# Two graph attention layers with layer norm over 8192 nodes

A Trainium2 kernel in raw Bass, and a series of changes to it. Each change is traced through the code, then its result is given.

The 8192 rows are held as 64 tiles of 128, and a first pass handles them in 16 groups of four: the vector engine forms layer-norm statistics, gpsimd raises the variance to the power -0.5, the scalar engine applies norm and ReLU into `h0`, and the tensor engine transposes and projects it through PSUM banks. The projected rows are staged by the scalar engine and stored to a DRAM table by the sync engine. A second, software-pipelined pass packs each adjacency tile, lists its edges, gathers the neighbours' rows by indirect DMA and sums them with attention weights in PSUM, and a third pass gathers and sums again for the cosine-attention layer. Many buffers are doubled by the parity `par`, and counting semaphores order the five engines. A flag selects a general path in place of the third pass.

## The inputs

The reference program's inputs, by name, type and shape:

~~~text
x: float32 [8192, 128]
adj: int32 [8192, 8192]
L0_gnn_W: float32 [128, 128]
L0_gnn_a: float32 [256, 1]
L1_gnn_Wq: float32 [128, 128]
L1_gnn_Wk: float32 [128, 128]
~~~

## The kernel

This version passes the check below. Parts that the changes do not touch are left out, as marked.

~~~python
from contextlib import ExitStack
import numpy as np
import concourse.bass as bass
from concourse import mybir
N = 8192
D = 128
P = 128
T = N // P
ROW = 132
GROUP = 4
CB = 512
NB = N // CB
SEG = 2048
SEGS = N // SEG
WORDS = SEG // 4
HITS = 8
SLOTS = 16
CHUNKS = 5
EDGES = CHUNKS * P
BASE = 64.0
LEAST_SUM = 2.0 ** -40
OWN = 3
TINY = 2.0 ** -100
FIRST = SLOTS
LANE = SLOTS + 3
INFO = SLOTS + 4
XLOADS = 4
CONSTS = 9
LN_EPS = 1e-5
COS_EPS = 1e-4
SLOPE = 0.01
MASKED0 = 1e12
MASKED1 = 9e15
F32 = mybir.dt.float32
I32 = mybir.dt.int32
U32 = mybir.dt.uint32
U8 = mybir.dt.uint8
ALU = mybir.AluOpType
ACT = mybir.ActivationFunctionType
AX = mybir.AxisListType
class Chain:
    def __init__(self, engine, done):
        self.engine, self.done, self.count, self.links = engine, done, 0, 0
    def link(self, instruction):
        self.count = self.count + 1
        self.links += 1
        instruction.then_inc(self.done, 1)
        self.engine.wait_ge(self.done, self.count)
        if not isinstance(self.count, int):
            self.engine.nop(nofuse=True)
    def mark(self, instruction):
        self.count = self.count + 1
        self.links += 1
        instruction.then_inc(self.done, 1)
    def need(self, count):
        if not isinstance(count, int) or count:
            self.engine.wait_ge(self.done, count)
            if not isinstance(count, int):
                self.engine.nop(nofuse=True)
    def settle(self):
        self.need(self.count)
    def repeated(self, turn, before, each):
        self.count = turn * each + before
        self.links, self.each = 0, each
def build(nc, x, adj, w0, a0, wq, wk, out):
    ctx = ExitStack()
    with ctx:
        def sb(name, shape, dt=F32):
            return ctx.enter_context(nc.sbuf_tensor(name, shape, dt))
        def sem(name):
            return ctx.enter_context(nc.semaphore(name))
        def dram(name, shape):
            return nc.dram_tensor(name, shape, F32, kind="Internal").ap()
# ... lines 74 to 79 left out
        X = sb("X", [P, T, D])
        H = sb("H", [P, T, D])
# ... lines 82 to 93 left out
        stats = sb("stats", [P, 2, GROUP, 6])
        mv = sb("mv", [P, 2, GROUP, 2])
        ve = sb("ve", [P, 2, GROUP])
        rstd = sb("rstd", [P, 2, GROUP])
        nmr = sb("nmr", [P, 2, GROUP])
        h0 = sb("h0", [P, 2, GROUP, D])
        h0T = sb("h0T", [P, 2, GROUP * D])
# ... lines 101 to 113 left out
        byte_column = sb("byte_column", [P, SEGS, HITS, 4])
        base_bias = sb("base_bias", [P, 1])
        dmax_1 = sb("dmax_1", [P, 1])
        dmax_p = sb("dmax_p", [P, 1])
# ... lines 118 to 143 left out
        G = sb("G", [P, 2, CHUNKS, ROW])
# ... lines 145 to 187 left out
        bank = [ctx.enter_context(nc.psum_tensor(f"bank{i}", [P, 512], F32)) for i in range(8)]
        x_loaded = [sem(f"x_loaded{c}") for c in range(4)]
        w_loaded = sem("w_loaded")
        consts = sem("consts")
        wT_ready = sem("wT_ready")
        wT_copied = sem("wT_copied")
# ... lines 194 to 197 left out
        var_ready = sem("var_ready")
        rstd_ready = sem("rstd_ready")
        nmr_ready = sem("nmr_ready")
        h0_ready = sem("h0_ready")
        h0_turned = sem("h0_turned")
        h0T_ready = sem("h0T_ready")
        h_ready = sem("h_ready")
        h_staged = sem("h_staged")
        d_staged = sem("d_staged")
        stored0 = [sem(f"stored0_{i}") for i in range(2)]
# ... lines 208 to 308 left out
        GROUPS = T // GROUP
        CHUNK = T // 4
        def pairs(eng, first, last, step):
            with eng.Fori(0, (last - first) // 2, 1) as i:
                step(i * 2 + first, first % 2)
                step(i * 2 + (first + 1), (first + 1) % 2)
# ... lines 315 to 356 left out
        def general_gpsimd(pool):
            with pool.Fori(0, T, 1) as t:
                pool.wait_ge(g_ve, t + 1)
                pool.nop(nofuse=True)
                nc.gpsimd.tensor_tensor(rs1[:, 0:1], ve1[:], minus_half[:, 0:1], ALU.pow).then_inc(g_rs, 1)
                pool.wait_ge(g_n2, t + 1)
                pool.nop(nofuse=True)
                nc.gpsimd.tensor_tensor(inv[:], n2[:], minus_half[:, 0:2], ALU.pow).then_inc(g_inv, 1)
        def general_scalar(act):
            for layer in range(2):
                with act.Fori(0, T, 1) as t:
# ... lines 368 to 380 left out
                    if layer == 0:
# ... lines 382 to 385 left out
                        act.nop(nofuse=True)
                        act.wait_ge(nmr_ready, GROUPS + t + 1)
                        act.nop(nofuse=True)
                        nc.scalar.activation(h2[:], X[:, t, :], ACT.Relu, bias=nm1[:, 0:1],
                                             scale=rs1[:, 0:1]).then_inc(g_h2, 1)
        def general_tensor(pe):
            pe.wait_ge(d_staged, GROUPS)
            pe.nop(nofuse=True)
            nc.tensor.transpose(bank[0][0:T, 0:P], dst[:], ident[:]).then_inc(g_dT, 1)
# ... lines 395 to 441 left out
        def general_vector(dve, chain):
# ... lines 443 to 447 left out
            for layer in range(2):
                start = chain.count
                LINKS = (18, 11)[layer]
                with dve.Fori(0, T, 1) as t:
# ... lines 452 to 474 left out
                    link(nc.vector.tensor_scalar(mask, wide_a, 0.0, None, ALU.is_gt))
                    link(nc.vector.tensor_tensor(wide_b, wide_b, mask, ALU.mult))
                    link(nc.vector.tensor_scalar(mask, mask, -1.0, big, ALU.add, ALU.mult))
                    link(nc.vector.tensor_tensor(wide_b, wide_b, mask, ALU.add))
                    nc.vector.tensor_reduce(rmax[:], wide_b, AX.X, ALU.max, negate=True) \
# ... lines 480 to 484 left out
                    with dve.Fori(0, NB, 1) as b:
# ... lines 486 to 494 left out
                        dve.nop(nofuse=True)
                    link(nc.vector.tensor_scalar(acc[:], acc[:], rden[:], None, ALU.mult))
                    if layer == 0:
                        nc.vector.tensor_scalar(row_b[:], acc[:], 0.0, None, ALU.min).then_inc(g_hp, 1)
# ... lines 499 to 510 left out
                        nc.vector.scalar_tensor_tensor(nm1[:, 0:1], mv1[:, 0:1], -1.0, rs1[:, 0:1],
                                                       ALU.mult, ALU.mult).then_inc(nmr_ready, 1)
                        dve.wait_ge(g_h2T, t + 1)
                        dve.nop(nofuse=True)
# ... lines 515 to 518 left out
                        link(nc.vector.tensor_copy(flat, bank[3][:, 0:2 * D]))
                        link(nc.vector.tensor_tensor(row_a[:], qk[:, 0], qk[:, 0], ALU.mult))
                        link(nc.vector.reduce_sum(n2[:, 0:1], row_a[:], AX.X))
                        link(nc.vector.tensor_tensor(row_a[:], qk[:, 1], qk[:, 1], ALU.mult))
                        link(nc.vector.reduce_sum(n2[:, 1:2], row_a[:], AX.X))
                        nc.vector.tensor_scalar(n2[:], n2[:], COS_EPS * COS_EPS, None, ALU.max) \
                            .then_inc(g_n2, 1)
                        dve.wait_ge(g_inv, t + 1)
                        dve.nop(nofuse=True)
                        nc.vector.tensor_scalar(qk[:, 0], qk[:, 0], inv[:, 0:1], None, ALU.mult)
                        nc.vector.tensor_scalar(qk[:, 1], qk[:, 1], inv[:, 1:2], None, ALU.mult) \
                            .then_inc(g_qks, 1)
                        dve.wait_ge(g_qkT, t + 1)
# ... lines 532 to 536 left out
                    else:
                        link(nc.vector.tensor_scalar(acc[:], acc[:], has[:], None, ALU.mult))
                        nc.vector.scalar_tensor_tensor(acc[:], H[:, t, :], hasnt[:], acc[:],
                                                       ALU.mult, ALU.add).then_inc(g_hp, 1)
                        dve.wait_ge(g_hp, T + t + 1)
                        dve.nop(nofuse=True)
# ... lines 543 to 548 left out
                        nc.vector.scalar_tensor_tensor(row_a[:], acc[:], 0.5, X[:, t, :],
                                                       ALU.mult, ALU.add).then_inc(g_out, 1)
                assert chain.links == LINKS, chain.links
                chain.count = start + T * LINKS
        LAGS = 8
        LAGS_B = 4
        DEEP = 4
        def after(eng, semaphore, value):
            if isinstance(value, int):
                if value > 0:
                    eng.wait_ge(semaphore, value)
            else:
                eng.wait_ge(semaphore, value)
                eng.nop(nofuse=True)
# ... lines 563 to 579 left out
        def due(s, lag):
            return not isinstance(s, int) or 0 <= s - lag < T
        def col(tile, t):
            return tile[:, bass.ds(t, 1)]
# ... lines 584 to 592 left out
        GB = wide[:, 0].bitcast(F32)[:, 0:DEEP * CHUNKS * ROW] \
            .rearrange("p (b c r) -> p b c r", b=DEEP, c=CHUNKS)
        def lanes(k):
            return (2, k * (D + 2)) if k < 3 else (4, 0)
        @block.sync
        def _(sp):
            for tile, source in ((w0x[:, 0:D], w0), (wq_sb[:], wq), (wk_sb[:], wk)):
                sp.dma_start(tile, source).then_inc(w_loaded, 16)
            for c in range(2):
                sp.dma_start(a_sb[:, 1 - c:2 - c], a0[c * D:(c + 1) * D, :]).then_inc(w_loaded, 16)
            for c in range(XLOADS):
                sp.dma_start(X[:, c * CHUNK:(c + 1) * CHUNK, :],
                             xv[:, c * CHUNK:(c + 1) * CHUNK, :]).then_inc(x_loaded[c], 16)
            def load_adj(t, par):
                for h in range(2):
                    after(sp, half_packed, 2 * t - 4 + h + 1)
                    sp.dma_start(wide[:, par, h * (N // 2):(h + 1) * (N // 2)],
                                 adjv[t][:, h * (N // 2):(h + 1) * (N // 2)]) \
                        .then_inc(adj_loaded[par][h], 16)
            load_adj(0, 0)
            load_adj(1, 1)
            def store_h(g, par):
                after(sp, h_staged, g + 1)
                sp.dma_start(table0v[:, bass.ds(g * GROUP, GROUP), :], stage[:, par]) \
                    .then_inc(stored0[par], 16)
            pairs(sp, 0, GROUPS, store_h)
            sp.wait_ge(spare_ready, 2)
            sp.dma_start(rows0[0:1, :], spare0[:]).then_inc(spare_stored, 16)
            sp.dma_start(rows1[0:1, :], spare1[:]).then_inc(spare_stored, 16)
            def step(s, par):
                if not isinstance(s, int) or s + 2 < T:
                    load_adj(s + 2, par)
                if due(s, 8):
                    after(sp, row_staged, s - 8 + 1)
                    sp.dma_start(table1t[s - 8], stage[:, par, 0]).then_inc(stored1[par], 16)
            for s in range(8):
                step(s, s % 2)
            with sp.Fori(0, (T - 10) // 2, 1) as i:
                step(i * 2 + 8, 0)
                step(i * 2 + 9, 1)
            for s in range(T - 2, T + LAGS):
                step(s, s % 2)
            for par in range(2):
                sp.wait_ge(stored1[par], 16 * T // 2)
            sp.wait_ge(flag_ready, 1)
            with sp.If(sp.value_load(flag[0:1, 0:1]) != 0):
                sp.wait_ge(u_ready, T)
                general_sync(sp)
            with sp.Else():
                def step_b(s, ph):
                    if due(s, 4):
                        after(sp, b_out, s - 4 + 1)
                        sp.dma_start(outv[s - 4], hp[:, ph % 2]).then_inc(b_stored[ph % 2], 16)
                steps(sp, LAGS_B, step_b, DEEP)
                for par in range(2):
                    sp.wait_ge(b_stored[par], 16 * T // 2)
        @block.gpsimd
        def _(pool):
            nc.gpsimd.memset(ident[:], 0.0).then_inc(consts, 1)
            nc.gpsimd.memset(ones[:], 1.0).then_inc(consts, 1)
            nc.gpsimd.memset(minus_half[:], -0.5).then_inc(consts, 1)
            nc.gpsimd.memset(stage[:], 1.0).then_inc(consts, 1)
            pool.wait_ge(consts, 4)
            nc.gpsimd.affine_select(out=ident[:], in_=ident[:], compare_op=ALU.not_equal, fill=1.0,
                                    base=0, pattern=[[-1, P]], channel_multiplier=1).then_inc(consts, 1)
            nc.gpsimd.memset(h0_sum[:], 0.0).then_inc(h0_added, 1)
            def rsqrt_var(g, par):
                after(pool, var_ready, g + 1)
                after(pool, h0_ready, g - 1)
                nc.gpsimd.tensor_tensor(rstd[:, par], ve[:, par], minus_half[:], ALU.pow) \
                    .then_inc(rstd_ready, 1)
            def add_h0(g, par):
                after(pool, h0_ready, g + 1)
                after(pool, h0_added, g + 1)
                nc.gpsimd.tensor_tensor(h0_sum[:], h0_sum[:], h0[:, par].rearrange("p k d -> p (k d)"),
                                        ALU.add).then_inc(h0_added, 1)
            def both(g, par):
                rsqrt_var(g, par)
                add_h0(g - 2, par)
            rsqrt_var(0, 0)
            rsqrt_var(1, 1)
            pairs(pool, 2, GROUPS, both)
            add_h0(GROUPS - 2, 0)
            add_h0(GROUPS - 1, 1)
            nc.gpsimd.memset(base_bias[:], BASE).then_inc(sp_const, 1)
            nc.gpsimd.affine_select(out=tri[:], in_=ones[:], compare_op=ALU.is_gt, fill=0.0,
                                    base=0, pattern=[[1, P]], channel_multiplier=-1).then_inc(sp_const, 1)
            def iota(tile, pattern, base, multiplier):
                nc.gpsimd.iota(tile, pattern, base=base, channel_multiplier=multiplier,
                               allow_small_or_imprecise_dtypes=True).then_inc(sp_const, 1)
            iota(lane[:], [[1, P]], 0, 0)
            iota(edge_mid[:], [[1, EDGES]], 0, 0)
            iota(edge_no[:], [[P, CHUNKS]], 0, 1)
            iota(slot_no[:], [[1, SLOTS]], 0, 0)
            iota(byte_column[:], [[SEG, SEGS], [0, HITS], [WORDS, 4]], 1, 0)
            for par in range(2):
                iota(row_info[:, par, LANE:LANE + 1], [[0, 1]], 1, 1)
            nc.gpsimd.memset(spare1[:, 0:D + 1], 0.0)
            nc.gpsimd.memset(spare1[:, D + 1:ROW], 1.0).then_inc(spare_ready, 1)
            def gather(buffer, ph, par, table, chunks, sems):
                for c in chunks:
                    nc.gpsimd.indirect_dma_start(
                        out=buffer[:, ph, c, :], out_offset=None, in_=table,
                        in_offset=bass.IndirectOffsetOnAxis(ap=gather_at[:, par, c:c + 1], axis=0)) \
                        .then_inc(sems[ph], 16)
            def step(s, par):
                odd = 1 - par
                if isinstance(s, int) and s == 4:
                    pool.wait_ge(spare_stored, 32)
                    for p in range(2):
                        pool.wait_ge(stored0[p], 16 * GROUPS // 2)
                if due(s, 4):
                    after(pool, listed, s - 4 + 1)
                    after(pool, collected, s - 6 + 1)
                    gather(G, par, par, rows0, (0, 1), gathered)
                if due(s, 7):
                    after(pool, v_ready, s - 7 + 1)
                    nc.gpsimd.tensor_tensor(rs1[:, odd:odd + 1], ve1[:], minus_half[:, 0:1], ALU.pow) \
                        .then_inc(r_ready, 1)
                if due(s, 4):
                    gather(G, par, par, rows0, (2,), gathered)
                if due(s, 5):
                    after(pool, weight_ready, s - 5 + 1)
                    after(pool, rows_copied, s - 5 + 1)
                    after(pool, collected, s - 7 + 1)
                    for c in range(OWN, CHUNKS):
                        last = nc.gpsimd.tensor_scalar(
                            collect[:, odd, c], lane[:], rows_now[:, odd, c - OWN:c - OWN + 1],
                            weight[:, odd, c:c + 1], ALU.is_equal, ALU.mult)
                    last.then_inc(pool_collected, 1)
                if due(s, 4):
                    gather(G, par, par, rows0, (3, 4), gathered)
                if due(s, 8):
                    after(pool, norms_kept, s - 8 + 1)
                    nc.gpsimd.tensor_tensor(invs[:, par], n2s[:, par], minus_half[:, 0:2],
                                            ALU.pow).then_inc(inv_ready, 1)
            steps(pool, LAGS, step)
# ... lines 730 to 735 left out
                def step_b(s, ph):
                    if due(s, 1):
                        after(pool, b_at, s - 1 + 1)
                        after(pool, b_sum, s - 5 + 1)
                        gather(GB, (ph - 1) % DEEP, (ph - 1) % 2, rows1, range(CHUNKS), b_gathered)
                steps(pool, LAGS_B, step_b, DEEP)
        @block.scalar
        def _(act):
            def norm_relu(g, par):
                after(act, nmr_ready, g + 1)
                after(act, h0_turned, g - 1)
                after(act, h0_added, g)
                for k in range(GROUP):
                    last = nc.scalar.activation(h0[:, par, k], X[:, g * GROUP + k, :], ACT.Relu,
                                                bias=nmr[:, par, k:k + 1], scale=rstd[:, par, k:k + 1])
                last.then_inc(h0_ready, 1)
            def stage_h(g, par):
                after(act, h_ready, g + 1)
                after(act, sources_kept, g - 1)
                after(act, stored0[par], 8 * (g - par))
                nc.scalar.activation(stage[:, par, 0:3, 0:D + 1],
                                     bank[2 + par][:, 0:3 * (D + 2)]
                                     .rearrange("p (k d) -> p k d", k=3)[:, :, 0:D + 1], ACT.Copy)
                nc.scalar.activation(stage[:, par, 3, 0:D + 1], bank[4 + par][:, 0:D + 1], ACT.Copy) \
                    .then_inc(h_staged, 1)
            def both(g, par):
                stage_h(g - 2, par)
                norm_relu(g, par)
            norm_relu(0, 0)
            norm_relu(1, 1)
            act.wait_ge(consts, 5)
            both(2, 0)
            both(3, 1)
            pairs(act, 4, GROUPS, both)
            stage_h(GROUPS - 2, 0)
            stage_h(GROUPS - 1, 1)
            act.wait_ge(sp_const, CONSTS)
            def pack(s, par, g):
                if g % 2 == 0:
                    after(act, adj_loaded[par][g // 2], (s - par) * 8 + 16)
                source = wide[:, par, g * SEG:(g + 1) * SEG].rearrange("p (b w) -> p w b", b=4)
                made = nc.scalar.activation(packed[:, par, g].rearrange("p (w b) -> p w b", b=4), source,
                                            ACT.Identity, bias=base_bias[:],
                                            accum_out=entries[:, s, g:g + 1])
                if g % 2 == 1:
                    made.then_inc(half_packed, 1)
            def step(s, par):
                odd = 1 - par
                if isinstance(s, int) and s == 7:
                    for p in range(2):
                        act.wait_ge(stored0[p], 16 * GROUPS // 2)
                if isinstance(s, int) and s == 2:
                    act.wait_ge(halved, 1)
                if due(s, 8):
                    after(act, m_ready, s - 8 + 1)
                    after(act, stored1[par], (s - 8 - par) * 8)
                    nc.scalar.activation(stage[:, par, 0, 0:D], X[:, s - 8, :], ACT.Relu,
                                         bias=nm1[:, par:par + 1], scale=rs1[:, par:par + 1]) \
                        .then_inc(f_ready, 1)
                if due(s, 0):
                    after(act, searched, s - 1)
                    pack(s, par, 0)
                if due(s, 6):
                    after(act, rd_ready, s - 6 + 1)
                    nc.scalar.activation(hp[:, par], agg[par][:, 0:D], ACT.Copy, scale=rd[:, par:par + 1]) \
                        .then_inc(hp_ready, 1)
                if due(s, 0):
                    pack(s, par, 1)
                if due(s, 5):
                    after(act, logit_ready, s - 5 + 1)
                    nc.scalar.activation(weight[:, odd], logit[:, odd], ACT.Exp).then_inc(weight_ready, 1)
                if due(s, 0):
                    pack(s, par, 2)
                if due(s, 2):
                    after(act, mid_ready, s - 2 + 1)
                    after(act, spread_ready, s - 4 + 1)
                    nc.scalar.activation(away[:, par], edge_mid[:], ACT.Abs, bias=col(neg_mid, s - 2)) \
                        .then_inc(away_ready, 1)
                if due(s, 8):
                    after(act, q_ready, s - 8 + 1)
                    for k in range(2):
                        last = nc.scalar.activation(unread[:, k], qku[par][:, k * D:(k + 1) * D], ACT.Square,
                                                    accum_out=n2s[:, par, k:k + 1])
                    last.then_inc(norms_ready, 1)
                if due(s, 0):
                    pack(s, par, 3)
                if due(s, 6):
                    after(act, min_ready, s - 6 + 1)
                    nc.scalar.activation(hmin[:, par], hmin[:, par], ACT.Exp).then_inc(exp_ready, 1)
                if due(s, 8):
                    after(act, inv_ready, s - 8 + 1)
                    nc.scalar.activation(H[:, s - 8, :], qku[par][:, 2 * D:3 * D], ACT.Copy,
                                         scale=invs[:, par, 1:2]).then_inc(u_ready, 1)
            steps(act, LAGS, step)
            act.wait_ge(flag_ready, 1)
            with act.If(act.value_load(flag[0:1, 0:1]) != 0):
                general_scalar(act)
            with act.Else():
                def step_b(s, ph):
                    par = ph % 2
                    if due(s, 0):
                        after(act, b_spread, s - 2 + 1)
                        nc.scalar.activation(away[:, par], edge_mid[:], ACT.Abs,
                                             bias=col(neg_mid, s)).then_inc(b_away, 1)
                    if due(s, 2):
                        after(act, b_dot, s - 2 + 1)
                        nc.scalar.activation(weight[:, par], logit[:, par], ACT.Exp).then_inc(b_weight, 1)
                steps(act, LAGS_B, step_b, DEEP)
        @block.tensor
        def _(pe):
            pe.wait_ge(w_loaded, 80)
            pe.wait_ge(consts, 5)
            nc.tensor.transpose(bank[4][:, 0:D], w0x[:, 0:D], ident[:])
            nc.tensor.transpose(bank[4][:, D:2 * D], wq_sb[:], ident[:])
            nc.tensor.transpose(bank[4][:, 2 * D:3 * D], wk_sb[:], ident[:])
            nc.tensor.matmul(bank[4][:, 3 * D:4 * D], wk_sb[:], wq_sb[:], start=True, stop=True) \
                .then_inc(wT_ready, 1)
            pe.wait_ge(wT_copied, 1)
            nc.tensor.matmul(bank[5][:, 0:2], w0T[:], a_sb[:], start=True, stop=True) \
                .then_inc(wp_ready, 1)
            pe.wait_ge(wp_copied, 1)
            def turn_h0(g, par):
                after(pe, h0_ready, g + 1)
                after(pe, h0T_ready, g - 1)
                for k in range(GROUP):
                    last = nc.tensor.transpose(bank[par][:, k * D:(k + 1) * D], h0[:, par, k], ident[:])
                last.then_inc(h0_turned, 1)
            def project(g, par):
                after(pe, h0T_ready, g + 1)
                after(pe, sources_kept, g - 1)
                for k in range(GROUP):
                    b, c = lanes(k)
                    last = nc.tensor.matmul(bank[b + par][:, c:c + D + 2], h0T[:, par, k * D:(k + 1) * D],
                                            w0x[:], start=True, stop=True)
                last.then_inc(h_ready, 1)
            def both(g, par):
                project(g - 1, 1 - par)
                turn_h0(g, par)
            turn_h0(0, 0)
            both(1, 1)
            both(2, 0)
            both(3, 1)
            pairs(pe, 4, GROUPS, both)
            project(GROUPS - 1, (GROUPS - 1) % 2)
            pe.wait_ge(h0_added, GROUPS + 1)
            for k in range(GROUP):
                last = nc.tensor.matmul(bank[7][:, 0:1], h0_sum[:, k * D:(k + 1) * D], ones[:, 0:1],
                                        start=(k == 0), stop=(k == GROUP - 1))
            last.then_inc(mean_done, 1)
            pe.wait_ge(mean_copied, 1)
            nc.tensor.matmul(bank[7][0:1, 0:D], h0_col[:], w0x[:, 0:D], start=True, stop=True) \
                .then_inc(mean_done, 1)
            pe.wait_ge(dmax_own, 1)
            nc.tensor.transpose(bank[6][0:1, 0:P], dmax_p[:], ident[:]).then_inc(dmax_turned, 1)
            pe.wait_ge(dmax_one, 1)
            nc.tensor.matmul(bank[6][:, 0:1], ones[0:1, :], dmax_1[0:1, :], start=True, stop=True) \
                .then_inc(dmax_all, 1)
            pe.wait_ge(sp_const, CONSTS)
            def step(s, par):
                odd = 1 - par
                if due(s, 8):
                    after(pe, f_ready, s - 8 + 1)
                    nc.tensor.transpose(turned, stage[:, par, 0, 0:D], ident[:]).then_inc(f_turned, 1)
                if due(s, 2):
                    after(pe, counted, s - 2 + 1)
                    after(pe, listed, s - 4 + 1)
                    nc.tensor.matmul(before[par], tri[:], count_1[:, par:par + 1], start=True, stop=True) \
                        .then_inc(summed, 1)
                if due(s, 8):
                    after(pe, fT_ready, s - 8 + 1)
                    after(pe, u_ready, s - 10 + 1)
                    nc.tensor.matmul(qku[par], h2T[:], wqk[:].rearrange("p a d -> p (a d)"),
                                     start=True, stop=True).then_inc(q_ready, 1)
                if due(s, 5):
                    after(pe, collect_ready, s - 5 + 1)
                    after(pe, pool_collected, s - 5 + 1)
                    after(pe, hp_ready, s - 7 + 1)
                    for c in range(CHUNKS):
                        last = nc.tensor.matmul(agg[odd], collect[:, odd, c], G[:, odd, c, 0:D + 2],
                                                start=(c == 0), stop=(c == CHUNKS - 1))
                    last.then_inc(collected, 1)
                if due(s, 2):
                    after(pe, spread_ready, s - 2 + 1)
                    for c in range(CHUNKS):
                        last = nc.tensor.matmul(by_edge[par][:, c], spread[:, par, c * P:(c + 1) * P],
                                                row_info[:, par], start=True, stop=True)
                    last.then_inc(spread_out, 1)
# ... lines 923 to 952 left out
        def _(dve):
            chain = Chain(dve, dve_done)
            link, mark = chain.link, chain.mark
            dve.wait_ge(wT_ready, 1)
            link(nc.vector.tensor_copy(wqk[:].rearrange("p a d -> p (a d)"), bank[4][:, D:4 * D]))
            nc.vector.tensor_copy(w0T[:], bank[4][:, 0:D]).then_inc(wT_copied, 1)
            dve.wait_ge(wp_ready, 1)
            nc.vector.tensor_copy(w0x[:, D:D + 2], bank[5][:, 0:2]).then_inc(wp_copied, 1)
            def keep_sources(g, par):
                after(dve, h_staged, g + 1)
                nc.vector.tensor_copy(source[:, bass.ds(g * GROUP, 3), 0],
                                      bank[2 + par][:, 0:3 * (D + 2)]
                                      .rearrange("p (k d) -> p k d", k=3)[:, :, D + 1])
                nc.vector.tensor_copy(source[:, bass.ds(g * GROUP + 3, 1), 0], bank[4 + par][:, D + 1:D + 2])
                nc.vector.tensor_copy(dst[:, bass.ds(g * GROUP, GROUP)], stage[:, par, :, D]) \
                    .then_inc(sources_kept, 1)
            dve.wait_ge(consts, 5)
            def front(g, par):
                odd = 1 - par
                if isinstance(g, int) and g * GROUP % CHUNK == 0 and g < GROUPS:
                    dve.wait_ge(x_loaded[g * GROUP // CHUNK], 16)
                new = not isinstance(g, int) or g < GROUPS
                if new:
                    for k in range(GROUP):
                        last = nc.vector.bn_stats(stats[:, par, k], X[:, g * GROUP + k, :])
                    mark(last)
                if not isinstance(g, int) or 1 < g <= GROUPS + 1:
                    after(dve, h0_turned, g - 1)
                    after(dve, h_ready, g - 3)
                    nc.vector.tensor_copy(h0T[:, par], bank[par][:]).then_inc(h0T_ready, 1)
                if new:
                    chain.settle()
                    for k in range(GROUP):
                        last = nc.vector.bn_aggr(mv[:, par, k], stats[:, par, k])
                    mark(last)
                if not isinstance(g, int) or g > 2:
                    keep_sources(g - 3, odd)
                if new:
                    chain.settle()
                    nc.vector.tensor_scalar(ve[:, par], mv[:, par, :, 1], LN_EPS, None, ALU.add) \
                        .then_inc(var_ready, 1)
                if not isinstance(g, int) or 0 < g <= GROUPS:
                    after(dve, rstd_ready, g)
                    nc.vector.scalar_tensor_tensor(nmr[:, odd], mv[:, odd, :, 0], -1.0, rstd[:, odd],
                                                   ALU.mult, ALU.mult).then_inc(nmr_ready, 1)
            for g in range(4):
                front(g, g % 2)
            for c in range(1, XLOADS):
                dve.wait_ge(x_loaded[c], 16)
            start = chain.count
            with dve.Fori(0, (GROUPS - 4) // 2, 1) as i:
                chain.repeated(i, start, 4)
                front(i * 2 + 4, 0)
                front(i * 2 + 5, 1)
            assert chain.links == 4, chain.links
            chain.count = start + (GROUPS - 4) // 2 * 4
            for g in range(GROUPS, GROUPS + 3):
                front(g, g % 2)
            dve.wait_ge(sources_kept, GROUPS)
            nc.vector.reduce_max(dmax_p[:], dst[:], AX.X).then_inc(dmax_own, 1)
            dve.wait_ge(mean_done, 1)
            nc.vector.tensor_scalar(h0_col[:], bank[7][:, 0:1], 1.0 / N, None, ALU.mult) \
                .then_inc(mean_copied, 1)
            dve.wait_ge(dmax_turned, 1)
# ... lines 1017 to 1023 left out
            link(nc.vector.scalar_tensor_tensor(source[:, :, 1], source[:, :, 1], SLOPE, source[:, :, 1],
                                                ALU.mult, ALU.max))
            dve.wait_ge(sp_const, CONSTS)
            nc.vector.tensor_scalar(edge_mid[:], edge_mid[:], 0.5, None, ALU.add).then_inc(halved, 1)
            def search_max(par, g):
                return nc.vector.max(top[:, par, g], words[:, par, g])
            def search_at(par, g):
                return nc.vector.max_index(at[:, par, g], top[:, par, g], words[:, par, g])
            def weigh(t, par, chunks, ready):
                for c in chunks:
                    last = nc.vector.tensor_scalar(collect[:, par, c], lane[:], edge_row[:, t, c:c + 1],
                                                   weight[:, par, c:c + 1], ALU.is_equal, ALU.mult)
                last.then_inc(ready, 1)
            MARKS = 23
            def step(s, par):
# ... lines 1039 to 1062 left out
                if due(s, 5):
                    mark(nc.vector.scalar_tensor_tensor(lz[:], z[:], SLOPE, z[:], ALU.mult, ALU.max))
                if due(s, 2):
                    mark(nc.vector.match_replace(cand_b[:], info[:, 0:8], cand[:], 0.0))
# ... lines 1067 to 1111 left out
                if due(s, 7):
                    after(dve, r_ready, s - 7 + 1)
                    nc.vector.scalar_tensor_tensor(nm1[:, odd:odd + 1], mv1[:, 0:1], -1.0,
                                                   rs1[:, odd:odd + 1], ALU.mult, ALU.mult) \
                        .then_inc(m_ready, 1)
                if due(s, 1):
                    search_at(odd, 1)
                chain.settle()
                if due(s, 3):
                    mark(nc.vector.tensor_tensor(picked[:], pick[:], by_edge[odd][:, :, 0:SLOTS], ALU.mult))
                if due(s, 2):
                    t = s - 2
                    after(dve, summed, t + 1)
                    nc.vector.scalar_tensor_tensor(col(neg_mid, t), count_1[:, par:par + 1], -0.5,
                                                   before[par], ALU.mult, ALU.subtract) \
                        .then_inc(mid_ready, 1)
                    nc.vector.tensor_copy(info[:, FIRST:FIRST + 1], before[par])
                    nc.vector.tensor_copy(info[:, FIRST + 1:FIRST + 3], source[:, t, :])
                    mark(nc.vector.tensor_scalar(col(reach, t), count_1[:, par:par + 1], 0.5, -0.25,
                                                 ALU.mult, ALU.add))
                if due(s, 5):
                    after(dve, weight_ready, s - 5 + 1)
# ... lines 1134 to 1160 left out
                if due(s, 8):
                    mark(nc.vector.tensor_scalar(half_f[:], col(count, s - 8), 0.0, 0.5,
                                                 ALU.is_equal, ALU.mult))
                half_at = chain.count
                if due(s, 1):
# ... lines 1166 to 1208 left out
            with dve.Else():
                chain.count = entry_count
                MARKS_B = 3
                def step_b(s, ph):
# ... lines 1213 to 1242 left out
                    if due(s, 4):
                        chain.need(rd_at)
                        after(dve, b_stored[par], (s - 4 - par) * 8)
                        nc.vector.scalar_tensor_tensor(hp[:, par], agg[par][:, 0:D], rd[:, par:par + 1],
                                                       X[:, s - 4, :], ALU.mult, ALU.add).then_inc(b_out, 1)
                    if due(s, 2):
                        chain.settle()
# ... lines 1250 to 1252 left out
def kernel(x, adj, L0_gnn_W, L0_gnn_a, L1_gnn_Wq, L1_gnn_Wk):
# ... lines 1254 to 1259 left out
    for name, a in (("x", x), ("adj", adj), ("w0", L0_gnn_W), ("a0", L0_gnn_a),
# ... lines 1261 to 1263 left out
        args.append(nc.dram_tensor(f"in_{name}", a.shape, _mybir.dt.from_np(a.dtype),
                                   kind="ExternalInput").ap())
    result = nc.dram_tensor("out_rows", (N, D), F32, kind="ExternalOutput")
# ... lines 1267 to 1270 left out
~~~

## The check

Each version is built for the chip and then run in the instruction-level simulator with its race detector on. The run must end, and the outputs must be finite and agree with the reference within bounds. A version can fail by a data race (a PSUM bank conflict among them), a semaphore race, a deadlock, NaN or inf, wrong values, a read of memory that it has not written, or a refusal by the build. The simulator fills memory that was never written with NaN and refuses most reads of bytes that still belong to an earlier tile.

## Change 1, to the kernel above

~~~diff
--- before.py
+++ after.py
@@ -25,7 +25,7 @@
 LANE = SLOTS + 3
 INFO = SLOTS + 4
 XLOADS = 4
-CONSTS = 9
+CONSTS = 8
 LN_EPS = 1e-5
 COS_EPS = 1e-4
 SLOPE = 0.01
@@ -651,8 +651,9 @@
             nc.gpsimd.memset(ident[:], 0.0).then_inc(consts, 1)
             nc.gpsimd.memset(ones[:], 1.0).then_inc(consts, 1)
             nc.gpsimd.memset(minus_half[:], -0.5).then_inc(consts, 1)
+            nc.gpsimd.memset(base_bias[:], BASE).then_inc(consts, 1)
             nc.gpsimd.memset(stage[:], 1.0).then_inc(consts, 1)
-            pool.wait_ge(consts, 4)
+            pool.wait_ge(consts, 5)
             nc.gpsimd.affine_select(out=ident[:], in_=ident[:], compare_op=ALU.not_equal, fill=1.0,
                                     base=0, pattern=[[-1, P]], channel_multiplier=1).then_inc(consts, 1)
             nc.gpsimd.memset(h0_sum[:], 0.0).then_inc(h0_added, 1)
@@ -674,7 +675,6 @@
             pairs(pool, 2, GROUPS, both)
             add_h0(GROUPS - 2, 0)
             add_h0(GROUPS - 1, 1)
-            nc.gpsimd.memset(base_bias[:], BASE).then_inc(sp_const, 1)
             nc.gpsimd.affine_select(out=tri[:], in_=ones[:], compare_op=ALU.is_gt, fill=0.0,
                                     base=0, pattern=[[1, P]], channel_multiplier=-1).then_inc(sp_const, 1)
             def iota(tile, pattern, base, multiplier):
@@ -763,13 +763,10 @@
                 norm_relu(g, par)
             norm_relu(0, 0)
             norm_relu(1, 1)
-            act.wait_ge(consts, 5)
+            act.wait_ge(consts, 6)
             both(2, 0)
             both(3, 1)
             pairs(act, 4, GROUPS, both)
-            stage_h(GROUPS - 2, 0)
-            stage_h(GROUPS - 1, 1)
-            act.wait_ge(sp_const, CONSTS)
             def pack(s, par, g):
                 if g % 2 == 0:
                     after(act, adj_loaded[par][g // 2], (s - par) * 8 + 16)
@@ -779,8 +776,15 @@
                                             accum_out=entries[:, s, g:g + 1])
                 if g % 2 == 1:
                     made.then_inc(half_packed, 1)
+            pack(0, 0, 0)
+            stage_h(GROUPS - 2, 0)
+            pack(0, 0, 1)
+            stage_h(GROUPS - 1, 1)
+            pack(0, 0, 2)
+            pack(0, 0, 3)
             def step(s, par):
                 odd = 1 - par
+                new = not isinstance(s, int) or 0 < s < T
                 if isinstance(s, int) and s == 7:
                     for p in range(2):
                         act.wait_ge(stored0[p], 16 * GROUPS // 2)
@@ -792,19 +796,19 @@
                     nc.scalar.activation(stage[:, par, 0, 0:D], X[:, s - 8, :], ACT.Relu,
                                          bias=nm1[:, par:par + 1], scale=rs1[:, par:par + 1]) \
                         .then_inc(f_ready, 1)
-                if due(s, 0):
+                if new:
                     after(act, searched, s - 1)
                     pack(s, par, 0)
                 if due(s, 6):
                     after(act, rd_ready, s - 6 + 1)
                     nc.scalar.activation(hp[:, par], agg[par][:, 0:D], ACT.Copy, scale=rd[:, par:par + 1]) \
                         .then_inc(hp_ready, 1)
-                if due(s, 0):
+                if new:
                     pack(s, par, 1)
                 if due(s, 5):
                     after(act, logit_ready, s - 5 + 1)
                     nc.scalar.activation(weight[:, odd], logit[:, odd], ACT.Exp).then_inc(weight_ready, 1)
-                if due(s, 0):
+                if new:
                     pack(s, par, 2)
                 if due(s, 2):
                     after(act, mid_ready, s - 2 + 1)
@@ -817,7 +821,7 @@
                         last = nc.scalar.activation(unread[:, k], qku[par][:, k * D:(k + 1) * D], ACT.Square,
                                                     accum_out=n2s[:, par, k:k + 1])
                     last.then_inc(norms_ready, 1)
-                if due(s, 0):
+                if new:
                     pack(s, par, 3)
                 if due(s, 6):
                     after(act, min_ready, s - 6 + 1)
@@ -844,7 +848,7 @@
         @block.tensor
         def _(pe):
             pe.wait_ge(w_loaded, 80)
-            pe.wait_ge(consts, 5)
+            pe.wait_ge(consts, 6)
             nc.tensor.transpose(bank[4][:, 0:D], w0x[:, 0:D], ident[:])
             nc.tensor.transpose(bank[4][:, D:2 * D], wq_sb[:], ident[:])
             nc.tensor.transpose(bank[4][:, 2 * D:3 * D], wk_sb[:], ident[:])
~~~

The `base_bias` memset moves to the front and is counted in `consts`, `CONSTS` becomes 8, the scalar engine drops its `sp_const` wait, and `pack(0, 0, ...)` is issued around the last two `stage_h` calls. Two things are to be checked: whether every remaining wait on `consts` and `sp_const` names a reachable count that covers the data read afterwards, and whether every gpsimd-written constant the scalar engine reads is complete by then.

`consts` gains five from the memsets of `ident`, `ones`, `minus_half`, `base_bias` and `stage`. `pool.wait_ge(consts, 5)` holds back the `affine_select` on `ident`, which adds the sixth. So 5 means all five memsets, and the 6 that the scalar and tensor engines ask for includes the finished identity. The vector engine still asks for 5, but it has already passed `dve.wait_ge(wT_ready, 1)`, raised by the tensor engine behind its own wait for 6. `sp_const` keeps `tri`, five iotas from `lane` to `byte_column` and two on `row_info`: 1 + 5 + 2 = 8, which is `CONSTS`.

`pack` reads `base_bias`, and `pack(0, 0, 0)` stands behind `act.wait_ge(consts, 6)`. `edge_mid` is read from step 2 on, behind `act.wait_ge(halved, 1)`; the vector engine raises `halved` only after `dve.wait_ge(sp_const, CONSTS)`. Both constants are complete.

The early packs wait for `adj_loaded[0]` at 16. Sync issues `load_adj(0, 0)` before any `store_h`, with negative `half_packed` counts, so nothing circular arises. `0 < s < T` keeps tile 0 from being packed twice.

Verdict: it passes the check.

Result: the version passed the check.

## Change 2, on top of change 1

~~~diff
--- before.py
+++ after.py
@@ -970,7 +970,7 @@
                 nc.vector.tensor_copy(source[:, bass.ds(g * GROUP + 3, 1), 0], bank[4 + par][:, D + 1:D + 2])
                 nc.vector.tensor_copy(dst[:, bass.ds(g * GROUP, GROUP)], stage[:, par, :, D]) \
                     .then_inc(sources_kept, 1)
-            dve.wait_ge(consts, 5)
+            dve.wait_ge(consts, 6)
             def front(g, par):
                 odd = 1 - par
                 if isinstance(g, int) and g * GROUP % CHUNK == 0 and g < GROUPS:
@@ -980,6 +980,10 @@
                     for k in range(GROUP):
                         last = nc.vector.bn_stats(stats[:, par, k], X[:, g * GROUP + k, :])
                     mark(last)
+                if not isinstance(g, int) or 0 < g <= GROUPS:
+                    after(dve, rstd_ready, g)
+                    nc.vector.scalar_tensor_tensor(nmr[:, odd], mv[:, odd, :, 0], -1.0, rstd[:, odd],
+                                                   ALU.mult, ALU.mult).then_inc(nmr_ready, 1)
                 if not isinstance(g, int) or 1 < g <= GROUPS + 1:
                     after(dve, h0_turned, g - 1)
                     after(dve, h_ready, g - 3)
@@ -995,10 +999,6 @@
                     chain.settle()
                     nc.vector.tensor_scalar(ve[:, par], mv[:, par, :, 1], LN_EPS, None, ALU.add) \
                         .then_inc(var_ready, 1)
-                if not isinstance(g, int) or 0 < g <= GROUPS:
-                    after(dve, rstd_ready, g)
-                    nc.vector.scalar_tensor_tensor(nmr[:, odd], mv[:, odd, :, 0], -1.0, rstd[:, odd],
-                                                   ALU.mult, ALU.mult).then_inc(nmr_ready, 1)
             for g in range(4):
                 front(g, g % 2)
             for c in range(1, XLOADS):
~~~

In `front`, the `nmr` computation for group g - 1, with its `rstd_ready` wait, moves ahead of the `h0T` copy, and the vector engine's `consts` wait rises to 6. Two things are to be checked: whether `rstd_ready` can reach g without any vector instruction issued after that wait, and whether `norm_relu(g - 3)` has finished reading `nmr[:, odd]` before it is overwritten.

`rstd_ready` reaches g through `rsqrt_var(g - 1)`, which waits for `var_ready` at g and `h0_ready` at g - 2. Take g = 8. `var_ready` 8 comes from `ve` in `front(7)`. `h0_ready` 6 comes from `norm_relu(5)`, which needs `nmr_ready` 6, issued in `front(6)`. Ahead of it on the scalar engine, `stage_h(3)` needs `h_ready` 4, hence `h0T_ready` 4 from `front(5)`, and `sources_kept` 2 from `front(4)`. Ahead of `rsqrt_var(7)`, `add_h0(4)` needs `h0_ready` 5. Every vector instruction in the chain belongs to an earlier `front`, so the wait ends.

The slot `nmr[:, odd]` last held group g - 3. `h0_ready` rises on the last of four activations, and the Trainium skill's page "PSUM — Partial Sum Buffer" gives ScalarE a strict FIFO queue, so count g - 2 closes `norm_relu(g - 3)`. gpsimd sees that count before it raises `rstd_ready` to g, so the overwrite follows the reads. `mv[:, odd]` is complete, because `ve` for g - 1 was issued behind `chain.settle()`.

`consts` at 6 is five memsets plus the `affine_select`.

Verdict: it passes the check.

Result: the version passed the check.

## Change 3, to the kernel above

~~~diff
--- before.py
+++ after.py
@@ -874,8 +874,8 @@
             turn_h0(0, 0)
             both(1, 1)
             both(2, 0)
-            both(3, 1)
-            pairs(pe, 4, GROUPS, both)
+            pairs(pe, 3, GROUPS - 1, both)
+            both(GROUPS - 1, (GROUPS - 1) % 2)
             project(GROUPS - 1, (GROUPS - 1) % 2)
             pe.wait_ge(h0_added, GROUPS + 1)
             for k in range(GROUP):
~~~

On the tensor engine, the rolled `pairs` loop over `both` now starts at group 3 and stops before `GROUPS - 1`, and the last group is issued separately. Two things are to be checked: whether `both` runs exactly once, in order, for each remaining group with the `par` that matches its buffers and banks, and whether the register-valued waits in `project` and `turn_h0` ask for the right counts from g = 3 on.

`GROUPS` is 64 // 4 = 16, so `pairs(pe, 3, GROUPS - 1, both)` makes (15 - 3) // 2 = 6 trips. Each calls `step(i * 2 + 3, 1)` and then `step(i * 2 + 4, 0)`, covering groups 3 and 4 up to 13 and 14. `both(GROUPS - 1, (GROUPS - 1) % 2)` is `both(15, 1)`. With the printed calls for 1 and 2, each group from 1 to 15 runs once, in order. Odd groups get `par` 1 and even groups 0, so `h0[:, par]`, `bank[par]` and `bank[b + par]` keep their parity, and `project(g - 1, 1 - par)` gets the opposite one.

For an integer, `after` skips counts of 0 or below; for a register it always waits. At g = 3, `project(2)` asks for `h0T_ready` 3 and `sources_kept` 1, and `turn_h0(3)` asks for `h0_ready` 4 and `h0T_ready` 2. All four are positive, so both forms demand the same. `sources_kept` 1 comes from `keep_sources(0)` in `front(3)`, and `h0T_ready` 3 from `front(4)`, which needs `h0_turned` 3 from `both(2, 0)` and `h_ready` 1 from `both(1, 1)`. Both precede the loop, so it proceeds.

Verdict: it passes the check.

Result: the version passed the check.

## Change 4, on top of change 2

~~~diff
--- before.py
+++ after.py
@@ -25,7 +25,7 @@
 LANE = SLOTS + 3
 INFO = SLOTS + 4
 XLOADS = 4
-CONSTS = 8
+CONSTS = 9
 LN_EPS = 1e-5
 COS_EPS = 1e-4
 SLOPE = 0.01
~~~

The constant `CONSTS`, the `sp_const` count that the tensor and vector engines wait for, goes from 8 to 9. Two things are to be checked: whether the increments that gpsimd makes to `sp_const` reach `CONSTS`, and whether `tri`, `lane`, `edge_mid` and the other tiles counted there are complete before the instructions behind those waits use them.

In the version it starts from, the `base_bias` memset adds to `consts`. What gpsimd adds to `sp_const` is one for `tri`, five for `lane`, `edge_mid`, `edge_no`, `slot_no` and `byte_column`, and two for `row_info`: 1 + 5 + 2 = 8. All of these are issued once, before gpsimd's `steps`. `CONSTS` is now 9, a count that these eight additions never reach.

At 8 every tile counted there would already be complete, so the data is not what is missing. The vector engine stops at `dve.wait_ge(sp_const, CONSTS)`, in front of the `tensor_scalar` on `edge_mid` that raises `halved`. The tensor engine stops at `pe.wait_ge(sp_const, CONSTS)`, before its steps.

The scalar engine packs tile 0 early and tile 1 in step 1, which brings `half_packed` to 4. In step 2 it meets `act.wait_ge(halved, 1)` while `halved` is 0. Sync, in its own step 2, calls `load_adj(4, 0)`, which waits for `half_packed` at 2 * 4 - 4 + 0 + 1 = 5. That fifth increment lies behind the scalar engine's wait, so the kernel deadlocks.

Verdict: it deadlocks.

Result: the version deadlocked.

~~~text
DeadlockException: Deadlock detected!
simulate(): machine quiescent with 6 timeline(s) still parked — deadlock:
  The program has branches, so an instruction said to be still to come may never run.
  Core 0: DVE is stuck at I-3012 (TensorScalarPtr, kernel.py:1031): sp_const (Sem132) is 8 and must be >= 9. Everything found on this core that adds to it has run; PL I-490 (Iota, kernel.py:681) is the last in program order.
  Core 0: PE is stuck at I-1990 (EventSemaphore, just before kernel.py:906): sp_const (Sem132) is 8 and must be >= 9. Everything found on this core that adds to it has run; PL I-490 (Iota, kernel.py:681) is the last in program order.
[cut]
~~~
